# Decoder block with self-attention, cross-attention, feed-forward and mixture of experts

A Trainium2 kernel in raw Bass, and a series of changes to it. Each change is traced through the code, then its result is given.

The kernel runs as a series of phases over 8 batches of 256 tokens, each phase a block in which Tensor, Scalar, Vector, Pool and Sync have their own instruction streams. Query projections and self-attention key projections are copied to `xf`, split into three bf16 parts by Vector and Pool, and stored to DRAM, from where the attention phases load them into `QP` and `KP`. Attention walks eight head pairs per batch through a software pipeline: `cross_plan` or `self_plan` lists what each engine does in a step and how many pairs ahead each piece runs. PSUM banks serve as rings for grains and scores, while `PO`, `PX` and `PM` hold sums, prepared rounds and maxima. Semaphore counts, many with a starting value, order the reuse of slots and banks.

## The inputs

The reference program's inputs, by name, type and shape:

~~~text
x: float32 [8, 256, 128]
ctx_1024: float32 [8, 1601, 128]
mask_Bx1x1xS2_ff0: float32 [8, 1, 1, 1601]
L0_attn_Wq: float32 [128, 128]
L0_attn_Wk: float32 [128, 128]
L0_attn_Wv: float32 [128, 128]
L0_attn_Wo: float32 [128, 128]
L0_attn_rel_emb: float32 [32, 16]
L0_xattn_cq_w: float32 [128, 128]
L0_xattn_cq_b: float32 [128]
L0_xattn_ck_w: float32 [128, 128]
L0_xattn_ck_b: float32 [128]
L0_xattn_cv_w: float32 [128, 128]
L0_xattn_cv_b: float32 [128]
L0_xattn_co_w: float32 [128, 128]
L0_xattn_co_b: float32 [128]
L0_xattn_co_g: float32 [128]
L0_xattn_co_be: float32 [128]
L0_xattn_sq_w: float32 [128, 128]
L0_xattn_sq_b: float32 [128]
L0_xattn_sk_w: float32 [128, 128]
L0_xattn_sk_b: float32 [128]
L0_xattn_sv_w: float32 [128, 128]
L0_xattn_sv_b: float32 [128]
L0_xattn_so_w: float32 [128, 128]
L0_xattn_so_b: float32 [128]
L0_xattn_so_g: float32 [128]
L0_xattn_so_be: float32 [128]
L0_xattn_fi_w: float32 [128, 512]
L0_xattn_fi_b: float32 [512]
L0_xattn_fo_w: float32 [512, 128]
L0_xattn_fo_b: float32 [128]
L0_xattn_fo_g: float32 [128]
L0_xattn_fo_be: float32 [128]
L0_ffn_w_gate: float32 [128, 8]
L0_ffn_w_gate_up: float32 [8, 128, 1024]
L0_ffn_w_down: float32 [8, 512, 128]
~~~

## The kernel

This version passes the check below. Parts that the changes do not touch are left out, as marked.

~~~python
import numpy as np
import concourse.bass as bass
from concourse import mybir
from contextlib import ExitStack
F32 = mybir.dt.float32
BF16 = mybir.dt.bfloat16
U32 = mybir.dt.uint32
ALU = mybir.AluOpType
ACT = mybir.ActivationFunctionType
AX = mybir.AxisListType
B, S, D = 8, 256, 128
H, HD = 16, 8
NCTX = 1601
TOK = B * S
NT = TOK // 128
QT = S // 128
PAIRS = H // 2
TERMS_Q = (0, 0, 0, 1, 1, 2)
TERMS_K = (0, 1, 2, 0, 1, 0)
TROWS = 2 * HD
ROW_M, ROW_MASK = TROWS * len(TERMS_Q), TROWS * len(TERMS_Q) + 3
K_RUNS = ((0, 3), (3 * TROWS, 2), (5 * TROWS, 1))
ONES = float(np.array([0x3F803F80], np.uint32).view(np.float32)[0])
SCALE = float(HD) ** -0.5
FF = 512
FT = FF // 128
E = 8
EPS = 1e-5
NBUCKET = 32
NREL = 2 * S - 1
BW = S + 128
CTX_TILES = (NCTX + 127) // 128
LAST_BATCH = B - 1
# ... lines 34 to 44 left out
class Build:
# ... lines 46 to 50 left out
    def sb(self, name, shape, dt=F32, stack=None):
        self.names += 1
        return (stack or self.stack).enter_context(self.nc.sbuf_tensor(f"{name}_{self.names}", shape, dt))
    def sem(self, name, stack):
        self.names += 1
        if not self.sems:
            stack.callback(self.clear)
        self.sems.append(self.nc.alloc_semaphore(f"{name}_{self.names}"))
        return self.sems[-1]
# ... lines 60 to 63 left out
def allocate(k):
# ... lines 65 to 83 left out
    k.BANK = [k.stack.enter_context(nc.psum_tensor(f"bank{i}", [128, 512], F32)) for i in range(8)]
    k.RING = [bank[:, :] for bank in k.BANK]
    k.PO, k.PX = k.BANK[6], k.BANK[7]
    def dram(name, shape, dt):
        return nc.dram_tensor(name, shape, dt, kind="Internal")
# ... lines 89 to 94 left out
ROW = {n: i for i, n in enumerate(["cv_b", "co_b", "co_g", "co_be", "sv_b", "so_b", "so_g", "so_be",
                                   "fo_b", "fo_g", "fo_be"])}
COL = {"cq": 0, "ck": 1, "sq": 2, "sk": 3, "fi": 4}
WQ = {"A": 0, "C": 2, "S": 4}
def permuted(ap):
    return ap.rearrange("a (p s d) -> a s d p", p=PAIRS, s=2)
def zeros(k, shape):
    return bass.AP(tensor=k.ins["zeros"].tensor, offset=0, ap=[[0, n] for n in shape] + [[1, TOK // 2]])
def phase_setup(k):
    nc, I = k.nc, k.ins
    with ExitStack() as st:
# ... lines 106 to 124 left out
        loads = [(k.X[:, :, :], I["x"].rearrange("b (q p) d -> p (b q) d", p=128)),
# ... lines 126 to 131 left out
                 (k.FO[:, :, :], I["fo_w"].rearrange("(f p) n -> p f n", p=128)),
                 (k.ROWS[:, :, :], I["row_vectors"].unsqueeze(0).broadcast_to([128, len(ROW), D]))]
        n_loads = 16 * len(loads)
        @block.sync
        def _(sp):
            for dst, src in loads:
                sp.dma_start(dst, src).then_inc(loaded, 16)
            sp.wait_ge(dve, 11)
            sp.dma_start(k.dU.ap().rearrange("a h n -> h a n"), fu[:, :, :]).then_inc(stored, 16)
            sp.dma_start(k.dV.ap(), fv[:, :]).then_inc(stored, 16)
            sp.wait_ge(filled, 3)
            sp.dma_start(k.QP[ROW_M:ROW_M + 3, :, :, :].rearrange("r p s n -> r (p s) n").bitcast(F32),
                         zeros(k, [3, 2 * PAIRS])).then_inc(stored, 16)
            sp.wait_ge(stored, 48)
        @block.gpsimd
        def _(pl):
            nc.gpsimd.memset(k.QP[96:128, :, :, :].bitcast(F32), ONES).then_inc(filled, 1)
            nc.gpsimd.memset(k.KP[96:128, :, :].bitcast(F32), 0.0).then_inc(filled, 1)
            pl.wait_ge(filled, 2)
            nc.gpsimd.memset(k.KP[96:99, :, :].bitcast(F32), ONES).then_inc(filled, 1)
        @block.vector
        def _(v):
            nc.vector.memset(k.HALF[:, :], -0.5)
            nc.vector.memset(k.QP[0:96, :, :, :].bitcast(F32), 0.0)
            v.wait_ge(loaded, n_loads)
            nc.vector.tensor_copy(k.ID[:, :], const[:, 0:128])
            nc.vector.tensor_copy(k.SEL[:, :], const[:, 256:])
            for i in range(4):
                nc.vector.tensor_copy(k.WQK[:, 2 + i, :].rearrange("a (s d p) -> a s d p", s=2, d=HD),
                                      permuted(qk[:, i, :])).then_inc(dve, 1)
            nc.vector.tensor_copy(k.FLIP[:, :], const[:, 128:256])
            nc.vector.tensor_copy(k.IDB[:, :], const[:, 0:128]).then_inc(dve, 1)
            for i in range(4):
# ... lines 165 to 191 left out
        def _(pe):
            pe.wait_ge(loaded, n_loads)
            for i in range(2):
                nc.tensor.matmul(k.RING[i][0:H, 0:NREL], emb[:, :], hot[:, i, :],
                                 start=True, stop=True).then_inc(table, 1)
            for i in range(4):
                last = nc.tensor.transpose(k.RING[2][:, 128 * i:128 * (i + 1)], raw[:, i, :], const[:, 0:128])
            last.then_inc(w_t, 1)
            pe.wait_ge(dve, 6)
            for i in range(8):
                last = nc.tensor.matmul(k.RING[3][:, i:i + 1], prow[0:1, i, :], const[0:1, 0:1],
                                        start=True, stop=True)
            last.then_inc(bias_t, 1)
def phase_norm(k, src, dst, then_transpose=True):
    nc = k.nc
    with ExitStack() as st:
# ... lines 208 to 216 left out
        def _(v):
            for t in range(NT):
                nc.vector.bn_stats(k.STAT[:, t, :], src[:, t, :]).then_inc(stats, 1)
            for t in range(NT):
                v.wait_ge(stats, t + 1)
                nc.vector.bn_aggr(k.MV[:, t, :], k.STAT[:, t, :]).then_inc(meanvar, 1)
            v.wait_ge(meanvar, NT)
            nc.vector.tensor_scalar(k.RSTD[:, :], k.MV[:, :, 1], EPS, None, ALU.add).then_inc(eps_added, 1)
            v.wait_ge(rstd, 1)
            for t in range(NT):
                nc.vector.tensor_scalar(dst[:, t, :], src[:, t, :], k.MV[:, t, 0:1], k.RSTD[:, t:t + 1],
                                        ALU.subtract, ALU.mult).then_inc(normed, 1)
        @block.gpsimd
        def _(pl):
            pl.wait_ge(eps_added, 1)
            nc.gpsimd.tensor_tensor(k.RSTD[:, :], k.RSTD[:, :], k.HALF[:, :], ALU.pow).then_inc(rstd, 1)
        @block.tensor
        def _(pe):
            for g in range(NT // 4):
                pe.wait_ge(normed, 4 * (g + 1))
                for j in range(4):
                    last = nc.tensor.transpose(k.RING[g][:, 128 * j:128 * (j + 1)], dst[:, 4 * g + j, :], k.ID[:, :])
                last.then_inc(turned, 1)
        @block.scalar
        def _(act):
            for g in range(NT // 4):
                act.wait_ge(turned, g + 1)
                nc.scalar.activation(k.XT[:, 512 * g:512 * (g + 1)], k.RING[g], ACT.Copy)
def split_parts(eng, ns, sem, base, parts, x):
    ns.tensor_copy(parts[0], x).then_inc(sem, 1)
    eng.wait_ge(sem, base + 1)
    ns.tensor_tensor(x, x, parts[0], ALU.subtract).then_inc(sem, 1)
    eng.wait_ge(sem, base + 2)
    ns.tensor_copy(parts[1], x).then_inc(sem, 1)
    eng.wait_ge(sem, base + 3)
    ns.tensor_tensor(parts[2], x, parts[1], ALU.subtract).then_inc(sem, 1)
def phase_projections(k, name, bq, bk, bv, keys):
    nc = k.nc
    wq, n = WQ[name], {"A": 0, "C": 1, "S": 2}[name]
    items = [(what, c) for c in range(4) for what in ("qk" if keys else "q")]
    with ExitStack() as st:
        xf = k.sb("xf", [128, 4, 512], stack=st)
        parts = k.sb("parts", [128, 2, 3, TOK], BF16, stack=st)
        mask = k.sb("mask", [B, NCTX], stack=st) if name == "C" else None
        mparts = k.sb("mparts", [B, 3, NCTX], BF16, stack=st) if name == "C" else None
        projected = k.sem("projected", st)
        copied = k.sem("copied", st)
        split = [k.sem("split_even", st), k.sem("split_odd", st)]
        v_ready = k.sem("v_ready", st)
        stored = k.sem("stored", st)
        mask_in = k.sem("mask_in", st)
        mask_split = k.sem("mask_split", st)
        block = st.enter_context(nc.Block())
        @block.tensor
        def _(pe):
            for i, (what, c) in enumerate(items):
                if i >= 4:
                    pe.wait_ge(copied, i - 3)
                nc.tensor.matmul(k.RING[4 + i % 4], k.WQK[:, wq + (what == "k"), :], k.XT[:, 512 * c:512 * (c + 1)],
                                 start=True, stop=True).then_inc(projected, 1)
            for g in range(NT // 4 if keys else 0):
                for j in range(4):
                    t = 4 * g + j
                    last = nc.tensor.matmul(k.RING[g][:, 128 * j:128 * (j + 1)], k.XT[:, 128 * t:128 * (t + 1)],
                                            k.WVO[:, wq, :], start=True, stop=True)
                last.then_inc(v_ready, 1)
        @block.scalar
        def _(act):
            for i, (what, c) in enumerate(items):
                act.wait_ge(projected, i + 1)
                if i >= 4:
                    act.wait_ge(split[i % 2], 4 * (i // 2 - 1))
                bias = (bq if what == "q" else bk)
                nc.scalar.activation(xf[:, i % 4, :], k.RING[4 + i % 4], ACT.Identity,
                                     bias=k.COLS[:, bias:bias + 1] if bias is not None else 0.0,
                                     scale=SCALE if what == "q" else 1.0).then_inc(copied, 1)
        def split_items(eng, ns, odd):
            for i, (what, c) in enumerate(items):
                if i % 2 == odd:
                    eng.wait_ge(copied, i + 1)
                    split_parts(eng, ns, split[odd], 4 * (i // 2),
                                [parts[:, int(what == "k"), a, 512 * c:512 * (c + 1)] for a in range(3)], xf[:, i % 4, :])
        @block.vector
        def _(v):
            split_items(v, nc.vector, 0)
            for g in range(NT // 4 if keys else 0):
                v.wait_ge(v_ready, g + 1)
                src = k.RING[g].rearrange("p (t d) -> p t d", t=4)
                if bv is None:
                    nc.vector.tensor_copy(k.VN[:, 4 * g:4 * g + 4, :], src)
                else:
                    nc.vector.tensor_tensor(k.VN[:, 4 * g:4 * g + 4, :], src,
                                            k.ROWS[:, bv:bv + 1, :].broadcast_to([128, 4, D]), ALU.add)
            if name == "C":
                v.wait_ge(mask_in, 16)
                split_parts(v, nc.vector, mask_split, 0, [mparts[:, a, :] for a in range(3)], mask[:, :])
        @block.gpsimd
        def _(pl):
            split_items(pl, nc.gpsimd, 1)
        @block.sync
        def _(sp):
            if name == "C":
                sp.dma_start(mask[:, :], k.ins["mask"].rearrange("b x y n -> (b x y) n")).then_inc(mask_in, 16)
            made = 0
            if name != "A":
                sp.dma_start(k.QP[ROW_M:ROW_M + 3, :, :, :].rearrange("r p s n -> r (p s) n").bitcast(F32),
                         zeros(k, [3, 2 * PAIRS])).then_inc(stored, 16)
                made += 1
            if name == "S":
                sp.dma_start(k.KP[ROW_MASK:ROW_MASK + 3, :, :].bitcast(F32), zeros(k, [3, PAIRS])).then_inc(stored, 16)
                made += 1
            for i, (what, c) in enumerate(items):
                sp.wait_ge(split[i % 2], 4 * (i // 2 + 1))
                dram = (k.dQ if what == "q" else k.dK)[n].ap().rearrange("a s d p n -> (s d p) a n")
                sp.dma_start(dram[:, :, 512 * c:512 * (c + 1)],
                             parts[:, int(what == "k"), :, 512 * c:512 * (c + 1)]).then_inc(stored, 16)
                made += 1
            if name == "C":
                sp.wait_ge(mask_split, 4)
                sp.dma_start(k.dMask.ap(), mparts[:, :, :]).then_inc(stored, 16)
                made += 1
            sp.wait_ge(stored, 16 * made)
def phase_load_bias(k):
    nc = k.nc
    with ExitStack() as st:
        flipped = [t[:, :, :].bitcast(BF16).rearrange("p t d -> p (t d)")[:, 0:H // 2 * BW] for t in (k.Y, k.CA)]
        loaded, turned, taken = k.sem("loaded", st), k.sem("turned", st), k.sem("taken", st)
# ... lines 344 to 347 left out
        def _(sp):
            for half in range(2):
                src = bass.AP(tensor=k.dV.ap().tensor, offset=half * H // 2 * NREL,
                              ap=[[1, 128], [NREL, H // 2], [1, BW]])
                sp.dma_start(flipped[half].rearrange("p (h c) -> p h c", h=H // 2), src).then_inc(loaded, 16)
            for a in range(3):
                src = bass.AP(tensor=k.dU.ap().tensor, offset=a * H * NREL, ap=[[1, 128], [NREL, H], [1, BW]])
                sp.dma_start(k.U[:, a, :, :], src).then_inc(loaded, 16)
            sp.wait_ge(loaded, 80)
        @block.tensor
        def _(pe):
            pe.wait_ge(loaded, 80)
            for i, (half, a) in enumerate(pieces):
                if i >= 2:
                    pe.wait_ge(taken, i - 1)
                nc.tensor.matmul(k.RING[i % 2], k.FLIP[:, :], flipped[half][:, a:a + 512], start=True, stop=True).then_inc(turned, 1)
        @block.scalar
        def _(act):
            for i, (half, a) in enumerate(pieces):
                act.wait_ge(turned, i + 1)
                o = half * (H // 2 * BW) + a
                nc.scalar.copy(out[:, o:o + 512], k.RING[i % 2]).then_inc(taken, 1)
def ring_slot(i, size, period):
    if i >= size:
        return i % size, size
    return i, i + period - max(n for n in range(period) if n % size == i)
def cross_plan(p):
    T, G, LEAD = CTX_TILES, 4 * QT * 2, 3
    rounds = {1: [("T", i, 0) for i in range(4)], 2: [("K", i, 0) for i in range(4)],
              3: [("V", 0, 0), ("V", 1, 0)], 4: [("V", 2, 0), ("V", 3, 0)]}.get(p, [])
    rounds = [("norm", 0, 0)] + rounds[:2] + [("m", 0, 2)] + rounds[2:]
    plan = []
    for j in range(T):
        t = j + LEAD
        plan.append(("s", t % T, 1 + t // T))
        if j % 2 == 0 and j // 2 < len(rounds):
            plan.append(rounds[j // 2])
        if j % 2 == 1 or j == T - 1:
            plan.append(("v", j // 2, 1))
        plan += [("g", g, 3) for g in range(G * j // T, G * (j + 1) // T)]
    return plan + [("o", 0, 1), ("neg", 0, 3)]
def self_plan(p):
    return [("norm", 0, 0), ("s", 0, 2), ("s", 1, 2), ("v", 0, 1), ("o", 0, 1), ("g", 0, 5), ("m", 0, 3), ("g", 1, 5),
            ("neg", 0, 5)]
def phase_attention(k, name):
    nc = k.nc
    cross, bias = name == "C", name == "A"
    T = CTX_TILES if cross else QT
    N = NCTX if cross else S
    rows = [min(128, N - 128 * t) for t in range(T)]
    CW = (NCTX + 3) // 4
    chunks = [(c * CW, min(CW, N - c * CW)) for c in range(4)]
    grains = ([(s, qt, a, w) for s in range(2) for qt in range(QT) for a, w in chunks]
              if cross else [(s, None, 0, N) for s in range(2)])
    G = len(grains)
    NV = (T + 1) // 2
    NP = 8 if cross else 4
    GRAIN_BANKS, SCORE_BANKS, PM = (k.BANK[0:3], k.BANK[3:6], k.PX) if cross else (k.BANK[0:2], k.BANK[3:6], k.BANK[2])
    NG = len(GRAIN_BANKS)
    EARLY = 3 if cross else 5
    fours = [list(range(t, min(t + 4, T))) for t in range(0, T, 4)]
    LOADS = len(K_RUNS) + 1
    QK_LOADS = 2 * len(TERMS_Q) + (0 if cross else len(K_RUNS))
    EXP0, PV0, READ0, ONE, SPLIT0, MT0 = 8, 8, 8, 1, 16, 4
    with ExitStack() as st:
        VP = k.sb("VP", [128, PAIRS, T, 2, HD + 1], stack=st)
        PT = k.sb("PT", [128, NP, 2 * S], stack=st) if cross else k.XT[:, :].rearrange("p (r n) -> p r n", r=NP)
        OT = k.sb("OT", [128, 2, S], stack=st)
        MG = k.sb("MG", [128, 4, 4, 4], stack=st)
        MN = k.sb("MN", [128, 4, 4], stack=st)
        MP = k.sb("MP", [128, 4, 4, 3], BF16, stack=st)
        REC = k.sb("REC", [128, QT, 2], stack=st)
        TOUCH = k.sb("TOUCH", [1, 8], stack=st)
        ZERO = k.sb("ZERO", [128, 1], stack=st)
        JUNK = k.sb("JUNK", [128, 4, S], BF16, stack=st) if bias else None
        if cross:
            CN = k.sb("CN", [128, T, D], stack=st)
            CT = k.sb("CT", [128, T * 128], stack=st)
            KF = k.sb("KF", [128, 2, CW], stack=st)
            KPARTS = k.sb("KPARTS", [128, 3, N], BF16, stack=st)
        def sem(n):
            return k.sem(n, st)
        m_ready, m_read = sem("m_ready"), sem("m_read")
        neg_ready, max_split, m_turned, m_rows = sem("neg_ready"), sem("max_split"), sem("m_turned"), sem("m_rows")
        s_ready, exp_done, pv_done = sem("s_ready"), sem("exp_done"), sem("pv_done")
        o_read, sums_turned, rec_done, sums_done = sem("o_read"), sem("sums_turned"), sem("rec_done"), sem("sums_done")
        qk_in = sem("qk_in")
        vp_ready, psum_cleared, vp_cleared = sem("vp_ready"), sem("psum_cleared"), sem("vp_cleared")
        vn_cleared = sem("vn_cleared")
        if cross:
            ctx_in, ctx_turned, ctx_t_taken = sem("ctx_in"), sem("ctx_turned"), sem("ctx_t_taken")
            k_made, k_taken, k_split, k_stored = sem("k_made"), sem("k_taken"), sem("k_split"), sem("k_stored")
            v_made, v_taken = sem("v_made"), sem("v_taken")
            kp_in = [sem(f"kp_in{p}") for p in range(PAIRS)]
        block = st.enter_context(nc.Block())
        def units(b, p, per, extra=0):
            return b * (PAIRS * per) + (p * per + extra)
        def shift(b, p, by):
            return (b, p + by) if p + by < PAIRS else (b + 1, p + by - PAIRS)
        def plan(b, p, last):
            items = []
            for what, i, ahead in (cross_plan(p) if cross else self_plan(p)):
# ... lines 450 to 454 left out
            return items
        def all_steps(eng, step):
            for p in range(-EARLY, 0):
                step(0, p, False)
# ... lines 459 to 467 left out
        def _(pe):
            pe.sem_inc(pv_done, PV0)
            pe.sem_inc(m_turned, MT0)
            px_user = {}
            def px_round(user, bank="PX"):
                if bank in px_user:
                    pe.wait_ge(*px_user[bank])
                px_user[bank] = user
            def keys(p, b, a, n):
# ... lines 477 to 479 left out
            def grain(b, p, g):
                s, qt, a, w = grains[g]
                slot, ago = ring_slot(p * G + g, NG, PAIRS * G)
                bank = GRAIN_BANKS[slot]
                pe.wait_ge(m_read, units(b, p, G, g - ago + 1 + READ0))
                if p == 0 and g == 0:
                    pe.wait_ge(qk_in, b * (16 * QK_LOADS) + 16 * QK_LOADS)
                if cross:
                    if g == 0:
# ... lines 489 to 497 left out
            def score_tile(b, p, t):
                if t == 0:
                    pe.wait_ge(m_rows, units(b, p, 1, 1))
                slot, ago = ring_slot(p * T + t, 3, PAIRS * T)
                bank = SCORE_BANKS[slot]
                pe.wait_ge(exp_done, units(b, p, T, t - ago + 1 + EXP0))
                n = rows[t]
                last = nc.tensor.matmul(bank[0:n, :], keys(p, b, 128 * t, n),
# ... lines 506 to 512 left out
            def values(b, p, i):
                tiles = [t for t in (2 * i, 2 * i + 1) if t < T]
                pe.wait_ge(exp_done, units(b, p, T, tiles[-1] + 1 + EXP0))
                if i == 0:
                    pe.wait_ge(o_read, units(b, p, 1, ONE))
                    pe.wait_ge(vp_ready, units(b, p, 1, 1))
                for t in tiles:
                    for s in range(2):
# ... lines 521 to 525 left out
            def max_rows(b, p):
                pe.wait_ge(max_split, units(b, p, 4, 4 + SPLIT0))
                px_round((m_rows, units(b, p, 1, 1)), "PX" if cross else "PM")
                out = PM[:, :].bitcast(BF16)
# ... lines 530 to 532 left out
            def head_sums(b, p):
                pe.wait_ge(o_read, units(b, p, 1, 1 + ONE))
                px_round((sums_done, units(b, p, 1, 1 + ONE)))
                for qt in range(QT):
# ... lines 537 to 539 left out
            def prepare(b, what, i):
# ... lines 541 to 556 left out
                else:
                    px_round((v_taken, done))
                    for j, t in enumerate(fours[i]):
                        m = rows[t]
                        last = nc.tensor.matmul(k.PX[0:m, 128 * j:128 * (j + 1)], CT[:, 128 * t:128 * t + m],
                                                k.WVO[:, WQ["C"], :], start=True, stop=True)
                    last.then_inc(v_made, 1)
            run = {"s": score_tile, "v": values, "g": grain, "m": lambda b, p, i: max_rows(b, p),
                   "norm": lambda b, p, i: head_sums(b, p)}
            def step(b, p, last):
                if p == 0:
                    if cross:
                        px_user["PX"] = (m_rows, units(b, 1, 1, 1))
                    else:
                        px_user["PX"], px_user["PM"] = (sums_done, units(b, 0, 1, ONE)), (m_rows, units(b, 2, 1, 1))
                for what, i, ub, up in plan(b, p, last):
                    if what in run:
                        run[what](ub, up, i)
                    elif what in ("T", "K", "V"):
                        prepare(ub, what, i)
            pe.wait_ge(psum_cleared, 2)
            for what, i in first_rounds:
                prepare(0, what, i)
            all_steps(pe, step)
        @block.scalar
        def _(act):
            act.sem_inc(exp_done, EXP0)
            act.sem_inc(o_read, ONE)
            def exponentials(b, p, t):
                act.wait_ge(s_ready, units(b, p, T, t + 1))
                unit, tile = divmod(p * T + t - NP, T)
                act.wait_ge(pv_done, b * (PAIRS * NV) + (unit * NV + tile // 2 + 1 + PV0))
                n = rows[t]
                nc.scalar.activation(PT[0:n, (p * T + t) % NP, :],
                                     SCORE_BANKS[ring_slot(p * T + t, 3, PAIRS * T)[0]][0:n, :],
                                     ACT.Exp).then_inc(exp_done, 1)
            def place_maxima(b, p):
                act.wait_ge(m_turned, units(b, p, 1, 1 + MT0))
                nc.scalar.copy(k.QP[ROW_M:ROW_M + 3, p, :, bass.ds(b * S, S)],
                               PM[:, :].bitcast(BF16)[ROW_M:ROW_M + 3, 0:2 * S].rearrange("r (s n) -> r s n", s=2)
                               ).then_inc(m_rows, 1)
            def read_sums(b, p):
                act.wait_ge(pv_done, units(b, p, NV, NV + PV0))
                act.wait_ge(sums_turned, units(b, p, 1, 0) + 1)
                nc.scalar.copy(OT[:, p % 2, :], k.PO[:, 0:S]).then_inc(o_read, 1)
            def take(b, what, i):
                if what == "T":
                    act.wait_ge(ctx_turned, b * 4 + (i + 1))
                    w = min(512, N - 512 * i)
                    nc.scalar.copy(CT[:, 512 * i:512 * i + w], k.PX[:, 0:w]).then_inc(ctx_t_taken, 1)
                else:
                    act.wait_ge(k_made, b * 4 + (i + 1))
                    act.wait_ge(k_split, b * 16 + (4 * (i - 1) + SPLIT0))
                    a, w = chunks[i]
                    nc.scalar.activation(KF[:, i % 2, 0:w], k.PX[:, 0:w], ACT.Identity,
                                         bias=k.COLS[:, COL["ck"]:COL["ck"] + 1]).then_inc(k_taken, 1)
            run = {"s": exponentials, "m": lambda b, p, i: place_maxima(b, p), "o": lambda b, p, i: read_sums(b, p)}
            def step(b, p, last):
                for what, i, ub, up in plan(b, p, last):
                    if what in run:
                        run[what](ub, up, i)
                    elif what in ("T", "K"):
                        take(ub, what, i)
            for what, i in first_rounds:
                if what != "V":
                    take(0, what, i)
            all_steps(act, step)
        @block.vector
        def _(v):
            v.sem_inc(m_read, READ0)
            v.sem_inc(sums_done, ONE)
            v.sem_inc(sums_turned, 1)
            nc.vector.memset(k.PO[:, :], 0.0).then_inc(psum_cleared, 1)
            nc.vector.memset(k.PX[:, :], 0.0).then_inc(psum_cleared, 1)
            def maxima(b, p, g):
                s, qt, a, w = grains[g]
                bank = GRAIN_BANKS[ring_slot(p * G + g, NG, PAIRS * G)[0]]
                if g == 0:
                    v.wait_ge(max_split, units(b, p, 4, SPLIT0 - 12))
                v.wait_ge(m_ready, units(b, p, G, g + 1))
                if cross:
                    nc.vector.tensor_reduce(MG[:, p % 4, 2 * s + qt, g % 4:g % 4 + 1], bank[:, 0:w],
# ... lines 639 to 651 left out
            def negate(b, p):
                v.wait_ge(m_read, units(b, p, G, G + READ0))
                if cross:
                    nc.vector.tensor_reduce(MN[:, p % 4, :], MG[:, p % 4, :, :], AX.X, ALU.max,
# ... lines 656 to 659 left out
            def divide(b, p):
                v.wait_ge(sums_turned, units(b, p, 1, 1 + 1))
                sums = k.PX[:, 0:32 * QT].rearrange("p (q c) -> p q c", q=QT)[:, :, 0:2 * (HD + 1)]
                sums = sums.rearrange("p q (s c) -> p q s c", s=2)
                nc.vector.reciprocal(REC[:, :, :], sums[:, :, :, HD]).then_inc(rec_done, 1)
                v.wait_ge(rec_done, units(b, p, 1, 1))
                out = k.CA[:, bass.ds(b * QT, QT), 16 * p:16 * (p + 1)].rearrange("p q (s c) -> p q s c", s=2)
                nc.vector.tensor_tensor(out, sums[:, :, :, 0:HD],
                                        REC[:, :, :].unsqueeze(3).broadcast_to([128, QT, 2, HD]),
                                        ALU.mult).then_inc(sums_done, 1)
            def take_values(b, i, first=False):
                v.wait_ge(v_made, b * 4 + (i + 1))
# ... lines 672 to 693 left out
        def _(pl):
# ... lines 695 to 699 left out
            def copy(out, x):
                zero = ZERO[:, :]
                while len(zero.shape) < len(x.shape):
                    zero = zero.unsqueeze(1)
                return nc.gpsimd.tensor_tensor(out, x, zero.broadcast_to(list(x.shape)), ALU.add)
            def split_maxima(b, p):
                pl.wait_ge(neg_ready, units(b, p, 1, 1))
                pl.wait_ge(m_turned, units(b, p, 1, MT0 - 3))
                x, parts = MN[:, p % 4, :], [MP[:, p % 4, :, a] for a in range(3)]
                copy(parts[0], x).then_inc(max_split, 1)
                pl.wait_ge(max_split, units(b, p, 4, 1 + SPLIT0))
                nc.gpsimd.tensor_tensor(x, x, parts[0], ALU.subtract).then_inc(max_split, 1)
                pl.wait_ge(max_split, units(b, p, 4, 2 + SPLIT0))
                copy(parts[1], x).then_inc(max_split, 1)
                pl.wait_ge(max_split, units(b, p, 4, 3 + SPLIT0))
                nc.gpsimd.tensor_tensor(parts[2], x, parts[1], ALU.subtract).then_inc(max_split, 1)
            def split_keys(b, i):
                pl.wait_ge(k_taken, b * 4 + (i + 1))
                a, w = chunks[i]
                x, parts, done = KF[:, i % 2, 0:w], [KPARTS[:, j, a:a + w] for j in range(3)], SPLIT0 - 4 + 4 * i
                copy(parts[0], x).then_inc(k_split, 1)
                pl.wait_ge(k_split, b * 16 + (done + 1))
                nc.gpsimd.tensor_tensor(x, x, parts[0], ALU.subtract).then_inc(k_split, 1)
                pl.wait_ge(k_split, b * 16 + (done + 2))
                copy(parts[1], x).then_inc(k_split, 1)
                pl.wait_ge(k_split, b * 16 + (done + 3))
                nc.gpsimd.tensor_tensor(parts[2], x, parts[1], ALU.subtract).then_inc(k_split, 1)
            def place_values(b, p):
                if cross:
                    copy(VP[:, p, :, :, 0:HD], k.VN[:, 0:T, 16 * p:16 * (p + 1)].rearrange("p t (s c) -> p t s c", s=2)
                         ).then_inc(vp_ready, 1)
# ... lines 731 to 733 left out
            def step(b, p, last):
                if p == PAIRS - 2 and not last:
                    if cross:
                        pl.wait_ge(v_taken, b * 4 + 8)
                    pl.wait_ge(pv_done, units(b, PAIRS - 2, NV, NV + PV0))
                    for slot in range(PAIRS - 1):
                        place_values(b + 1, slot)
                if p == PAIRS - 1 and not last:
                    pl.wait_ge(pv_done, units(b, PAIRS - 1, NV, NV + PV0))
                    place_values(b + 1, PAIRS - 1)
                for what, i, ub, up in plan(b, p, last):
# ... lines 745 to 760 left out
        def _(sp):
            which = {"A": 0, "C": 1, "S": 2}[name]
            dQ, dK = (d[which].ap().rearrange("a s d p n -> (a s d) p n") for d in (k.dQ, k.dK))
            def load_batch(b):
                tokens = bass.ds(b * S, S)
                if not cross:
                    for r, parts in K_RUNS:
                        sp.dma_start(k.KP[r:r + TROWS * parts, :, tokens],
                                     dK[0:TROWS * parts, :, tokens]).then_inc(qk_in, 16)
                for t, part in enumerate(TERMS_Q):
                    for s in range(2):
                        r, src = TROWS * t + HD * s, TROWS * part + HD * s
                        sp.dma_start(k.QP[r:r + HD, :, s, tokens], dQ[src:src + HD, :, tokens]).then_inc(qk_in, 16)
            if not cross:
                with sp.Fori(0, B) as b:
                    load_batch(b)
                    sp.wait_ge(qk_in, b * (16 * QK_LOADS) + 16 * QK_LOADS)
                return
            ctx = k.ins["ctx"].rearrange("b n d -> (b n) d")
            dC = k.dC.ap().rearrange("b a s d p n -> (b a s d) p n")
            dM = k.dMask.ap().rearrange("b a n -> (b a) n")
            full = NCTX // 128
            per_batch = 3 * TROWS
            def load_context(b):
                sp.dma_start(CN[:, 0:full, :], ctx[bass.ds(b * NCTX, full * 128), :]
                             .rearrange("(t p) d -> p t d", p=128)).then_inc(ctx_in, 16)
                sp.dma_start(CN[0:rows[full], full, :],
                             ctx[bass.ds(b * NCTX + full * 128, rows[full]), :]).then_inc(ctx_in, 16)
            def store_parts(b):
                sp.wait_ge(k_split, b * 16 + (16 + SPLIT0 - 4))
                for a in range(3):
                    sp.dma_start(dC[bass.ds(b * per_batch + TROWS * a, TROWS), :, :].rearrange("r p n -> (r p) n"),
                                 KPARTS[:, a, :]).then_inc(k_stored, 16)
                sp.wait_ge(k_stored, b * 48 + 48)
            def load_keys(b, p):
                for r, parts in K_RUNS:
                    sp.dma_start(k.KP[r:r + TROWS * parts, p, 0:N],
                                 dC[bass.ds(b * per_batch, TROWS * parts), p, :]).then_inc(kp_in[p], 16)
                sp.dma_start(k.KP[ROW_MASK:ROW_MASK + 3, p, 0:N], dM[bass.ds(b * 3, 3), :]).then_inc(kp_in[p], 16)
            load_context(0)
            load_batch(0)
            store_parts(0)
            for p in range(PAIRS):
                load_keys(0, p)
            with sp.Fori(0, LAST_BATCH) as b:
                sp.wait_ge(ctx_turned, b * 4 + 4)
                load_context(b + 1)
                sp.wait_ge(qk_in, b * (16 * QK_LOADS) + 16 * QK_LOADS)
                load_batch(b + 1)
                store_parts(b + 1)
                for p in range(PAIRS):
                    sp.wait_ge(s_ready, units(b, p, T, T))
                    load_keys(b + 1, p)
def phase_output(k, o_weight, o_bias, residual, gain, beta, ffn=False):
    nc = k.nc
    with ExitStack() as st:
        CT = k.sb("CT", [128, 2, 512], stack=st)
        GE = k.sb("GE", [128, 2, FT, 512], stack=st) if ffn else None
        HS = k.sb("HS", [128, NT, D], stack=st)
        SQ = k.sb("SQ", [128, NT], stack=st)
# ... lines 821 to 824 left out
        NG = NT // 4
        block = st.enter_context(nc.Block())
        @block.tensor
        def _(pe):
# ... lines 829 to 862 left out
            if gain is not None:
                for g in range(NG):
                    pe.wait_ge(done, g + 1)
                    for j in range(4):
                        last = nc.tensor.transpose(k.RING[g][:, 128 * j:128 * (j + 1)], k.Y[:, 4 * g + j, :], k.ID[:, :])
                    last.then_inc(turned, 1)
        @block.scalar
        def _(act):
            for g in range(NG):
                if ffn:
                    if g >= 2:
                        act.wait_ge(projected, g - 1)
                    for f in range(FT):
                        i = FT * g + f
                        act.wait_ge(ca_turned, i + 1)
                        nc.scalar.activation(GE[:, g % 2, f, :], k.RING[i % 4], ACT.Gelu,
                                             bias=k.COLS[:, COL["fi"] + f:COL["fi"] + f + 1]).then_inc(ca_taken, 1)
                else:
                    act.wait_ge(ca_turned, g + 1)
                    if g >= 2:
                        act.wait_ge(projected, g - 1)
                    nc.scalar.copy(CT[:, g % 2, :], k.RING[g % 2]).then_inc(ca_taken, 1)
            if gain is not None:
                for g in range(NG):
                    act.wait_ge(turned, g + 1)
                    nc.scalar.copy(k.XT[:, 512 * g:512 * (g + 1)], k.RING[g])
        @block.vector
        def _(v):
# ... lines 891 to 904 left out
            if gain is not None:
# ... lines 906 to 911 left out
                for g in range(NG):
# ... lines 913 to 921 left out
                    nc.vector.tensor_tensor(k.Y[:, four, :], HS[:, four, :],
                                            k.ROWS[:, beta:beta + 1, :].broadcast_to([128, 4, D]),
                                            ALU.add).then_inc(done, 1)
                if ffn:
                    v.wait_ge(done, NG)
                    nc.vector.tensor_tensor(k.X[:, :, :], k.X[:, :, :], k.Y[:, :, :], ALU.add)
        @block.gpsimd
        def _(pl):
            if gain is not None:
                pl.wait_ge(eps_added, 1)
                nc.gpsimd.tensor_tensor(k.RSTD[:, :], k.RSTD[:, :], k.HALF[:, :], ALU.pow).then_inc(rstd, 1)
def phase_experts(k):
    nc = k.nc
    CH = 4
    with ExitStack() as st:
        WG = k.sb("WG", [128, E], stack=st)
        WU = k.sb("WU", [128, 2, 2 * FF], stack=st)
        WD = k.sb("WD", [128, 2, FT, D], stack=st)
        LG = k.sb("LG", [128, NT, E], stack=st)
        TOP = k.sb("TOP", [128, NT, 8], stack=st)
        IDX = k.sb("IDX", [128, NT, 8], U32, stack=st)
        IDXF = k.sb("IDXF", [128, NT, 2], stack=st)
        IOTA = k.sb("IOTA", [128, E], stack=st)
        ONE1 = k.sb("ONE1", [128, NT, E], stack=st)
        ONE2 = k.sb("ONE2", [128, NT, E], stack=st)
        MX = k.sb("MX", [128, NT], stack=st)
        DEN = k.sb("DEN", [128, NT], stack=st)
        SI = k.sb("SI", [128, 4, 512], stack=st)
        AC = k.sb("AC", [128, 2, FT, 512], stack=st)
# ... lines 951 to 954 left out
        Z = 4
# ... lines 956 to 958 left out
        PER = CH * FT
        @block.sync
        def _(sp):
            sp.dma_start(WG[:, :], k.ins["w_gate"]).then_inc(small_in, 16)
            sp.dma_start(IOTA[:, :], k.ins["iota"]).then_inc(small_in, 16)
            def load(e, slot):
                sp.dma_start(WU[:, slot, :], gu[bass.ds(e * D, D), :]).then_inc(w_in[slot], 16)
                sp.dma_start(WD[:, slot, :, :],
                             dn[bass.ds(e * FF, FF), :].rearrange("(f p) n -> p f n", p=128)).then_inc(w_in[slot], 16)
            load(0, 0)
            load(1, 1)
            with sp.Fori(0, E // 2 - 1) as i:
                for slot in range(2):
                    sp.wait_ge(down, i * (2 * CH) + CH * (slot + 1))
                    load(i * 2 + (slot + 2), slot)
            sp.wait_ge(added, E * CH + Z)
            sp.dma_start(k.out.rearrange("b (q p) d -> p (b q) d", p=128), k.X[:, :, :]).then_inc(out_done, 16)
            sp.wait_ge(out_done, 16)
        @block.tensor
        def _(pe):
            pe.wait_ge(small_in, 32)
            for t in range(NT):
                last = nc.tensor.matmul(k.PX[:, E * t:E * (t + 1)], k.XT[:, 128 * t:128 * (t + 1)], WG[:, :],
                                        start=True, stop=True)
            last.then_inc(logits, 1)
            def up(e, slot, c):
                for f in range(FT):
                    i = e * PER + (c * FT + f)
                    pe.wait_ge(silu_done, i - 1 + Z)
                    nc.tensor.matmul(k.RING[f % 2], WU[:, slot, 128 * f:128 * (f + 1)], k.XT[:, 512 * c:512 * (c + 1)],
                                     start=True, stop=True).then_inc(g_made, 1)
                    pe.wait_ge(act_done, i - 1 + Z)
                    nc.tensor.matmul(k.RING[2 + f % 2], WU[:, slot, FF + 128 * f:FF + 128 * (f + 1)],
                                     k.XT[:, 512 * c:512 * (c + 1)], start=True, stop=True).then_inc(u_made, 1)
            def down_products(e, slot, c):
                pe.wait_ge(act_done, e * PER + (c * FT + FT + Z))
                pe.wait_ge(added, e * CH + (c - 1 + Z))
                for j in range(4):
                    for f in range(FT):
                        last = nc.tensor.matmul(k.RING[4 + c % 2][:, 128 * j:128 * (j + 1)],
                                                AC[:, c % 2, f, 128 * j:128 * (j + 1)], WD[:, slot, f, :],
                                                start=(f == 0), stop=(f == FT - 1))
                last.then_inc(down, 1)
                return last
            with pe.Fori(0, E // 2) as i:
                for slot in range(2):
                    e = i * 2 + slot
                    pe.wait_ge(w_in[slot], i * 32 + 32)
                    up(e, slot, 0)
                    for c in range(CH):
                        if c + 1 < CH:
                            up(e, slot, c + 1)
                        down_products(e, slot, c)
        @block.scalar
        def _(act):
            act.sem_inc(silu_done, Z)
            act.wait_ge(step, 2)
            nc.scalar.activation(LG[:, :, :], LG[:, :, :], ACT.Exp).then_inc(exp_done, 1)
            with act.Fori(0, E) as e:
                for c in range(CH):
                    for f in range(FT):
                        i = e * PER + (c * FT + f)
                        act.wait_ge(g_made, i + 1)
                        act.wait_ge(act_done, i - 3 + Z)
                        nc.scalar.activation(SI[:, f, :], k.RING[f % 2], ACT.Silu).then_inc(silu_done, 1)
# ... lines 1024 to 1124 left out
def kernel(**inputs):
# ... lines 1126 to 1132 left out
    for name, a in data.items():
        arrays[f"in_{name}"] = a
        ins[name] = nc.dram_tensor(f"in_{name}", a.shape, _mybir.dt.from_np(a.dtype), kind="ExternalInput").ap()
    out = nc.dram_tensor("out", (B, S, D), F32, kind="ExternalOutput").ap()
# ... lines 1137 to 1140 left out
~~~

## The check

Each version is built for the chip and then run in the instruction-level simulator with its race detector on. The run must end, and the outputs must be finite and agree with the reference within bounds. A version can fail by a data race (a PSUM bank conflict among them), a semaphore race, a deadlock, NaN or inf, wrong values, a read of memory that it has not written, or a refusal by the build. The simulator fills memory that was never written with NaN and refuses most reads of bytes that still belong to an earlier tile.

## Change 1, to the kernel above

This one passes the check and is taken as given; some later changes start from it.

~~~diff
--- before.py
+++ after.py
@@ -254,6 +254,8 @@
     nc = k.nc
     wq, n = WQ[name], {"A": 0, "C": 1, "S": 2}[name]
     items = [(what, c) for c in range(4) for what in ("qk" if keys else "q")]
+    owner = [int(i % 4 == 3) for i in range(len(items))]
+    turn = [owner[:i + 1].count(owner[i]) for i in range(len(items))]
     with ExitStack() as st:
         xf = k.sb("xf", [128, 4, 512], stack=st)
         parts = k.sb("parts", [128, 2, 3, TOK], BF16, stack=st)
@@ -261,7 +263,7 @@
         mparts = k.sb("mparts", [B, 3, NCTX], BF16, stack=st) if name == "C" else None
         projected = k.sem("projected", st)
         copied = k.sem("copied", st)
-        split = [k.sem("split_even", st), k.sem("split_odd", st)]
+        split = [k.sem("split_v", st), k.sem("split_pool", st)]
         v_ready = k.sem("v_ready", st)
         stored = k.sem("stored", st)
         mask_in = k.sem("mask_in", st)
@@ -285,16 +287,16 @@
             for i, (what, c) in enumerate(items):
                 act.wait_ge(projected, i + 1)
                 if i >= 4:
-                    act.wait_ge(split[i % 2], 4 * (i // 2 - 1))
+                    act.wait_ge(split[owner[i - 4]], 4 * turn[i - 4])
                 bias = (bq if what == "q" else bk)
                 nc.scalar.activation(xf[:, i % 4, :], k.RING[4 + i % 4], ACT.Identity,
                                      bias=k.COLS[:, bias:bias + 1] if bias is not None else 0.0,
                                      scale=SCALE if what == "q" else 1.0).then_inc(copied, 1)
-        def split_items(eng, ns, odd):
+        def split_items(eng, ns, which):
             for i, (what, c) in enumerate(items):
-                if i % 2 == odd:
+                if owner[i] == which:
                     eng.wait_ge(copied, i + 1)
-                    split_parts(eng, ns, split[odd], 4 * (i // 2),
+                    split_parts(eng, ns, split[which], 4 * (turn[i] - 1),
                                 [parts[:, int(what == "k"), a, 512 * c:512 * (c + 1)] for a in range(3)], xf[:, i % 4, :])
         @block.vector
         def _(v):
@@ -326,7 +328,7 @@
                 sp.dma_start(k.KP[ROW_MASK:ROW_MASK + 3, :, :].bitcast(F32), zeros(k, [3, PAIRS])).then_inc(stored, 16)
                 made += 1
             for i, (what, c) in enumerate(items):
-                sp.wait_ge(split[i % 2], 4 * (i // 2 + 1))
+                sp.wait_ge(split[owner[i]], 4 * turn[i])
                 dram = (k.dQ if what == "q" else k.dK)[n].ap().rearrange("a s d p n -> (s d p) a n")
                 sp.dma_start(dram[:, :, 512 * c:512 * (c + 1)],
                              parts[:, int(what == "k"), :, 512 * c:512 * (c + 1)]).then_inc(stored, 16)
@@ -373,9 +375,9 @@
     return i, i + period - max(n for n in range(period) if n % size == i)
 def cross_plan(p):
     T, G, LEAD = CTX_TILES, 4 * QT * 2, 3
-    rounds = {1: [("T", i, 0) for i in range(4)], 2: [("K", i, 0) for i in range(4)],
-              3: [("V", 0, 0), ("V", 1, 0)], 4: [("V", 2, 0), ("V", 3, 0)]}.get(p, [])
-    rounds = [("norm", 0, 0)] + rounds[:2] + [("m", 0, 2)] + rounds[2:]
+    rounds = {1: [("T", i, 0) for i in range(4)], 2: [("K", 0, 0), ("K", 1, 0)],
+              3: [("K", 2, 0), ("K", 3, 0)], 4: [("V", 0, 0), ("V", 1, 0)], 5: [("V", 2, 0), ("V", 3, 0)]}.get(p, [])
+    rounds = [("norm", 0, 0), ("m", 0, 2)] + rounds
     plan = []
     for j in range(T):
         t = j + LEAD
@@ -387,8 +389,8 @@
         plan += [("g", g, 3) for g in range(G * j // T, G * (j + 1) // T)]
     return plan + [("o", 0, 1), ("neg", 0, 3)]
 def self_plan(p):
-    return [("norm", 0, 0), ("s", 0, 2), ("s", 1, 2), ("v", 0, 1), ("o", 0, 1), ("g", 0, 5), ("m", 0, 3), ("g", 1, 5),
-            ("neg", 0, 5)]
+    return [("s", 0, 2), ("s", 1, 2), ("v", 0, 1), ("g", 0, 6), ("m", 0, 4), ("norm", 0, 0), ("o", 0, 1), ("g", 1, 6),
+            ("neg", 0, 6)]
 def phase_attention(k, name):
     nc = k.nc
     cross, bias = name == "C", name == "A"
@@ -404,11 +406,11 @@
     NP = 8 if cross else 4
     GRAIN_BANKS, SCORE_BANKS, PM = (k.BANK[0:3], k.BANK[3:6], k.PX) if cross else (k.BANK[0:2], k.BANK[3:6], k.BANK[2])
     NG = len(GRAIN_BANKS)
-    EARLY = 3 if cross else 5
+    EARLY = 3 if cross else 6
     fours = [list(range(t, min(t + 4, T))) for t in range(0, T, 4)]
     LOADS = len(K_RUNS) + 1
     QK_LOADS = 2 * len(TERMS_Q) + (0 if cross else len(K_RUNS))
-    EXP0, PV0, READ0, ONE, SPLIT0, MT0 = 8, 8, 8, 1, 16, 4
+    EXP0, PV0, READ0, ONE, SPLIT0, MT0 = 8, 8, 8, 1, 20, 4
     with ExitStack() as st:
         VP = k.sb("VP", [128, PAIRS, T, 2, HD + 1], stack=st)
         PT = k.sb("PT", [128, NP, 2 * S], stack=st) if cross else k.XT[:, :].rearrange("p (r n) -> p r n", r=NP)
@@ -423,7 +425,7 @@
         if cross:
             CN = k.sb("CN", [128, T, D], stack=st)
             CT = k.sb("CT", [128, T * 128], stack=st)
-            KF = k.sb("KF", [128, 2, CW], stack=st)
+            KF = k.sb("KF", [128, 4, CW], stack=st)
             KPARTS = k.sb("KPARTS", [128, 3, N], BF16, stack=st)
         def sem(n):
             return k.sem(n, st)
@@ -568,7 +570,7 @@
                     if cross:
                         px_user["PX"] = (m_rows, units(b, 1, 1, 1))
                     else:
-                        px_user["PX"], px_user["PM"] = (sums_done, units(b, 0, 1, ONE)), (m_rows, units(b, 2, 1, 1))
+                        px_user["PX"], px_user["PM"] = (sums_done, units(b, 0, 1, ONE)), (m_rows, units(b, 3, 1, 1))
                 for what, i, ub, up in plan(b, p, last):
                     if what in run:
                         run[what](ub, up, i)
@@ -772,9 +774,10 @@
                         r, src = TROWS * t + HD * s, TROWS * part + HD * s
                         sp.dma_start(k.QP[r:r + HD, :, s, tokens], dQ[src:src + HD, :, tokens]).then_inc(qk_in, 16)
             if not cross:
-                with sp.Fori(0, B) as b:
-                    load_batch(b)
+                load_batch(0)
+                with sp.Fori(0, B - 1) as b:
                     sp.wait_ge(qk_in, b * (16 * QK_LOADS) + 16 * QK_LOADS)
+                    load_batch(b + 1)
                 return
             ctx = k.ins["ctx"].rearrange("b n d -> (b n) d")
             dC = k.dC.ap().rearrange("b a s d p n -> (b a s d) p n")
~~~

## Change 2, on top of change 1

~~~diff
--- before.py
+++ after.py
@@ -382,8 +382,8 @@
     for j in range(T):
         t = j + LEAD
         plan.append(("s", t % T, 1 + t // T))
-        if j % 2 == 0 and j // 2 < len(rounds):
-            plan.append(rounds[j // 2])
+        if j % 2 == 0 and 0 < j <= 2 * len(rounds):
+            plan.append(rounds[j // 2 - 1])
         if j % 2 == 1 or j == T - 1:
             plan.append(("v", j // 2, 1))
         plan += [("g", g, 3) for g in range(G * j // T, G * (j + 1) // T)]
@@ -570,7 +570,7 @@
                     if cross:
                         px_user["PX"] = (m_rows, units(b, 1, 1, 1))
                     else:
-                        px_user["PX"], px_user["PM"] = (sums_done, units(b, 0, 1, ONE)), (m_rows, units(b, 3, 1, 1))
+                        px_user["PX"], px_user["PM"] = (sums_done, units(b, 0, 1, ONE)), (m_rows, units(b, 2, 1, 1))
                 for what, i, ub, up in plan(b, p, last):
                     if what in run:
                         run[what](ub, up, i)
@@ -718,7 +718,7 @@
             def split_keys(b, i):
                 pl.wait_ge(k_taken, b * 4 + (i + 1))
                 a, w = chunks[i]
-                x, parts, done = KF[:, i % 2, 0:w], [KPARTS[:, j, a:a + w] for j in range(3)], SPLIT0 - 4 + 4 * i
+                x, parts, done = KF[:, i, 0:w], [KPARTS[:, j, a:a + w] for j in range(3)], SPLIT0 - 4 + 4 * i
                 copy(parts[0], x).then_inc(k_split, 1)
                 pl.wait_ge(k_split, b * 16 + (done + 1))
                 nc.gpsimd.tensor_tensor(x, x, parts[0], ALU.subtract).then_inc(k_split, 1)
~~~

The change starts the rounds of `cross_plan` one slot later, seeds `px_user["PM"]` with unit 2 of `m_rows`, and indexes `KF` by `i` in `split_keys`. Two things are to be checked: whether `take` and `split_keys` address the same `KF` slot for every chunk, and whether the seeded `m_rows` count covers the last `max_rows` written to `PM` before the batch's first.

`take` copies chunk `i` to `KF[:, i % 2, 0:w]`, so the four chunks land in slots 0, 1, 0, 1. `split_keys` now reads `KF[:, i, 0:w]`, slots 0, 1, 2, 3 of the `[128, 4, CW]` allocation. Chunks 0 and 1 agree. For chunk 2 Pool waits for `k_taken` at 4b + 3, which shows the chunk copied, but into slot 0. `copy(parts[0], x)` then reads slot 2, where `take` never puts anything. Those bytes are whatever an earlier tensor left there, and the simulator refuses the read. On a chip, key columns from 802 on would be split from stale data.

With `("m", 0, 4)` the last `max_rows` before step 0 is unit (b, 3), while the seed 8b + 3 names unit (b, 2), one short. The gap is covered: `values` for unit (b, 1), earlier in step 0, waits for `o_read` at 8b + 2, which is `read_sums` of (b, 0), and Scalar's strict FIFO queue holds that behind `place_maxima` of (b, 3). The `KF` read is what fails.

Verdict: it reads memory that it has not written, or goes out of bounds.

Result: the version read memory that it had not written, or went out of bounds.

~~~text
RuntimeError: Attempt to read data for sbuf tensor KF_136 (id: 68) accessed memory that's potentially conflicting with
  - UQ_58 (line 53, 
~~~

## Change 3, on top of change 1

~~~diff
--- before.py
+++ after.py
@@ -382,8 +382,8 @@
     for j in range(T):
         t = j + LEAD
         plan.append(("s", t % T, 1 + t // T))
-        if j % 2 == 0 and j // 2 < len(rounds):
-            plan.append(rounds[j // 2])
+        if j % 2 == 0 and 0 < j <= 2 * len(rounds):
+            plan.append(rounds[j // 2 - 1])
         if j % 2 == 1 or j == T - 1:
             plan.append(("v", j // 2, 1))
         plan += [("g", g, 3) for g in range(G * j // T, G * (j + 1) // T)]
@@ -608,9 +608,9 @@
                     nc.scalar.copy(CT[:, 512 * i:512 * i + w], k.PX[:, 0:w]).then_inc(ctx_t_taken, 1)
                 else:
                     act.wait_ge(k_made, b * 4 + (i + 1))
-                    act.wait_ge(k_split, b * 16 + (4 * (i - 1) + SPLIT0))
+                    act.wait_ge(k_split, b * 16 + (4 * (i - 3) + SPLIT0 - 4))
                     a, w = chunks[i]
-                    nc.scalar.activation(KF[:, i % 2, 0:w], k.PX[:, 0:w], ACT.Identity,
+                    nc.scalar.activation(KF[:, i, 0:w], k.PX[:, 0:w], ACT.Identity,
                                          bias=k.COLS[:, COL["ck"]:COL["ck"] + 1]).then_inc(k_taken, 1)
             run = {"s": exponentials, "m": lambda b, p, i: place_maxima(b, p), "o": lambda b, p, i: read_sums(b, p)}
             def step(b, p, last):
@@ -718,7 +718,7 @@
             def split_keys(b, i):
                 pl.wait_ge(k_taken, b * 4 + (i + 1))
                 a, w = chunks[i]
-                x, parts, done = KF[:, i % 2, 0:w], [KPARTS[:, j, a:a + w] for j in range(3)], SPLIT0 - 4 + 4 * i
+                x, parts, done = KF[:, i, 0:w], [KPARTS[:, j, a:a + w] for j in range(3)], SPLIT0 - 4 + 4 * i
                 copy(parts[0], x).then_inc(k_split, 1)
                 pl.wait_ge(k_split, b * 16 + (done + 1))
                 nc.gpsimd.tensor_tensor(x, x, parts[0], ALU.subtract).then_inc(k_split, 1)
~~~

The change starts the rounds of `cross_plan` one slot later, indexes `KF` by chunk in `take` and `split_keys`, and lowers the count of `k_split` that `take` awaits. Two things are to be checked: whether that `k_split` count shows the previous contents of the `KF` slot fully split, and whether every round still fits in the plan, with `max_rows` ahead of the `score_tile` that needs its `m_rows`.

`SPLIT0` is 20 here, and `split_keys` awaits `SPLIT0 - 4 + 1` after its very first increment, so `k_split` starts at 16 and gains 4 per chunk. `take` now awaits 16b + 4(i - 3) + 16, which is 16b + 4i + 4. Slot `i` last held chunk `i` of batch b - 1, and once that chunk is split the count is 16 + 16(b - 1) + 4(i + 1), the same number. In batch 0 the largest count awaited is 16, the starting value, and all four slots are fresh. `take` and `split_keys` both address `KF[:, i, 0:w]`, and the allocation has four slots.

`rounds` holds at most six entries: `norm`, `m` and four of `T`. They now sit at j = 2, 4, 6, 8, 10, 12, and j runs to 12 because `CTX_TILES` is 13, so none is dropped. `("m", 0, 2)` falls at j = 4. The score tile that awaits its `m_rows` is `("s", 0, 2)`, produced at t = 13, j = 10. Tensor and Scalar walk the same list, so `max_rows` and `place_maxima` both come first.

Verdict: it passes the check.

Result: the version passed the check.

## Change 4, to the kernel above

~~~diff
--- before.py
+++ after.py
@@ -139,7 +139,7 @@
             sp.wait_ge(dve, 11)
             sp.dma_start(k.dU.ap().rearrange("a h n -> h a n"), fu[:, :, :]).then_inc(stored, 16)
             sp.dma_start(k.dV.ap(), fv[:, :]).then_inc(stored, 16)
-            sp.wait_ge(filled, 3)
+            sp.wait_ge(filled, 4)
             sp.dma_start(k.QP[ROW_M:ROW_M + 3, :, :, :].rearrange("r p s n -> r (p s) n").bitcast(F32),
                          zeros(k, [3, 2 * PAIRS])).then_inc(stored, 16)
             sp.wait_ge(stored, 48)
@@ -152,7 +152,7 @@
         @block.vector
         def _(v):
             nc.vector.memset(k.HALF[:, :], -0.5)
-            nc.vector.memset(k.QP[0:96, :, :, :].bitcast(F32), 0.0)
+            nc.vector.memset(k.QP[0:96, :, :, :].bitcast(F32), 0.0).then_inc(filled, 1)
             v.wait_ge(loaded, n_loads)
             nc.vector.tensor_copy(k.ID[:, :], const[:, 0:128])
             nc.vector.tensor_copy(k.SEL[:, :], const[:, 256:])
@@ -774,7 +774,6 @@
             if not cross:
                 with sp.Fori(0, B) as b:
                     load_batch(b)
-                    sp.wait_ge(qk_in, b * (16 * QK_LOADS) + 16 * QK_LOADS)
                 return
             ctx = k.ins["ctx"].rearrange("b n d -> (b n) d")
             dC = k.dC.ap().rearrange("b a s d p n -> (b a s d) p n")
@@ -805,7 +804,6 @@
             with sp.Fori(0, LAST_BATCH) as b:
                 sp.wait_ge(ctx_turned, b * 4 + 4)
                 load_context(b + 1)
-                sp.wait_ge(qk_in, b * (16 * QK_LOADS) + 16 * QK_LOADS)
                 load_batch(b + 1)
                 store_parts(b + 1)
                 for p in range(PAIRS):
~~~

The change makes the Vector memset of `QP[0:96]` increment `filled`, raises Sync's wait on it to 4, and removes Sync's `qk_in` waits from both batch loops. Two things are to be checked: whether Pool's `filled` wait for 2 still implies its own `KP[96:128]` memset has finished, and whether a batch's `qk_in` count is reached only once that batch's loads have landed.

Pool sets `QP[96:128]` to `ONES` and clears `KP[96:128]`, each adding 1 to `filled`, then runs `pl.wait_ge(filled, 2)` before `KP[96:99]` is set to `ONES`. Vector's memset of `QP[0:96]` now adds 1 as well, with no wait ahead of it and nothing ordering it against Pool. Pool's `QP` memset plus Vector's already make 2, so the count no longer stands for the `KP[96:128]` memset. The check rejects this ambiguous wait. These memsets alone would not harm a chip: the Trainium skill's GPSIMD page says a core starts the next Pool instruction once its share of the last is finished, and the same core owns rows 96 to 98 in both. Sync's wait for 4 needs all four increments and holds.

Without Sync's `qk_in` waits, loads of batch b + 1 may be in flight beside those of batch b on one semaphore, so batch b's count can fill early. That second fault is real, but it lies in the attention phases, which use the `QP` and `KP` that `phase_setup` is still filling here.

Verdict: it fails with a semaphore race.

Result: the version failed with a semaphore race.

~~~text
SemaphoreRace: Pool (I-74) waits for semaphore $106 filled_38 >= 2, which can be met by Pool (I-71) (incremented it to 1), Pool (I-72) (incremented it to 2) and also by Pool (I-71) (incremented it to 1), DVE (I-78) (incremented it to 3): on hardware the wait may pass after either.
~~~

## Change 5, to the kernel above

~~~diff
--- before.py
+++ after.py
@@ -387,8 +387,8 @@
         plan += [("g", g, 3) for g in range(G * j // T, G * (j + 1) // T)]
     return plan + [("o", 0, 1), ("neg", 0, 3)]
 def self_plan(p):
-    return [("norm", 0, 0), ("s", 0, 2), ("s", 1, 2), ("v", 0, 1), ("o", 0, 1), ("g", 0, 5), ("m", 0, 3), ("g", 1, 5),
-            ("neg", 0, 5)]
+    return [("s", 0, 2), ("s", 1, 2), ("v", 0, 1), ("g", 0, 6), ("m", 0, 4), ("norm", 0, 0), ("o", 0, 1), ("g", 1, 6),
+            ("neg", 0, 6)]
 def phase_attention(k, name):
     nc = k.nc
     cross, bias = name == "C", name == "A"
@@ -404,7 +404,7 @@
     NP = 8 if cross else 4
     GRAIN_BANKS, SCORE_BANKS, PM = (k.BANK[0:3], k.BANK[3:6], k.PX) if cross else (k.BANK[0:2], k.BANK[3:6], k.BANK[2])
     NG = len(GRAIN_BANKS)
-    EARLY = 3 if cross else 5
+    EARLY = 3 if cross else 6
     fours = [list(range(t, min(t + 4, T))) for t in range(0, T, 4)]
     LOADS = len(K_RUNS) + 1
     QK_LOADS = 2 * len(TERMS_Q) + (0 if cross else len(K_RUNS))
@@ -772,9 +772,10 @@
                         r, src = TROWS * t + HD * s, TROWS * part + HD * s
                         sp.dma_start(k.QP[r:r + HD, :, s, tokens], dQ[src:src + HD, :, tokens]).then_inc(qk_in, 16)
             if not cross:
-                with sp.Fori(0, B) as b:
-                    load_batch(b)
+                load_batch(0)
+                with sp.Fori(0, B - 1) as b:
                     sp.wait_ge(qk_in, b * (16 * QK_LOADS) + 16 * QK_LOADS)
+                    load_batch(b + 1)
                 return
             ctx = k.ins["ctx"].rearrange("b n d -> (b n) d")
             dC = k.dC.ap().rearrange("b a s d p n -> (b a s d) p n")
~~~

The change reorders `self_plan` with longer leads, raises `EARLY` to 6 for the self-attention phases, and drops Sync's wait after their last `load_batch`. Two things are to be checked: whether the `m_rows` count seeded in `px_user["PM"]` covers the last unit written to `PM` before each batch's first step, and whether the four slots of `MN` and `MP` are released before units at the new leads reuse them.

`("m", 0, 4)` makes unit (b, 3) the last one in `PM` before step 0 of batch b, and step 0 writes (b, 4). The seed stays `units(b, 2, 1, 1)`, 8b + 3, which covers units up to (b, 2). Ahead of `m` in step 0 stands `("v", 0, 1)`: `values` for (b, 1) waits for `o_read` at 8b + 2. As `o_read` starts at 1, that is `read_sums` of (b, 0), which Scalar issues one step earlier, after `place_maxima` of (b, 3). The Trainium skill's PSUM page gives Scalar a strict FIFO queue, so `PM` has been read.

`max_split` starts at 16 and gains 4 per unit. `maxima` at g = 0 awaits 32b + 4p + 4, so unit p - 4, the previous user of slot `p % 4` in `MN`, is split. `split_maxima` awaits `m_turned` at 8b + p + 1 from a start of 4, so that unit's `MP` has been turned. At step p, unit p + 6 needs unit p + 2, which was split at step p - 4 and turned at step p - 2, so no wait closes a circle.

Verdict: it passes the check.

Result: the version passed the check.

## Change 6, on top of change 3

~~~diff
--- before.py
+++ after.py
@@ -292,11 +292,11 @@
                 nc.scalar.activation(xf[:, i % 4, :], k.RING[4 + i % 4], ACT.Identity,
                                      bias=k.COLS[:, bias:bias + 1] if bias is not None else 0.0,
                                      scale=SCALE if what == "q" else 1.0).then_inc(copied, 1)
-        def split_items(eng, ns, which):
+        def split_items(eng, ns, odd):
             for i, (what, c) in enumerate(items):
-                if owner[i] == which:
+                if i % 2 == odd:
                     eng.wait_ge(copied, i + 1)
-                    split_parts(eng, ns, split[which], 4 * (turn[i] - 1),
+                    split_parts(eng, ns, split[odd], 4 * (i // 2),
                                 [parts[:, int(what == "k"), a, 512 * c:512 * (c + 1)] for a in range(3)], xf[:, i % 4, :])
         @block.vector
         def _(v):
@@ -328,7 +328,7 @@
                 sp.dma_start(k.KP[ROW_MASK:ROW_MASK + 3, :, :].bitcast(F32), zeros(k, [3, PAIRS])).then_inc(stored, 16)
                 made += 1
             for i, (what, c) in enumerate(items):
-                sp.wait_ge(split[owner[i]], 4 * turn[i])
+                sp.wait_ge(split[i % 2], 4 * (i // 2 + 1))
                 dram = (k.dQ if what == "q" else k.dK)[n].ap().rearrange("a s d p n -> (s d p) a n")
                 sp.dma_start(dram[:, :, 512 * c:512 * (c + 1)],
                              parts[:, int(what == "k"), :, 512 * c:512 * (c + 1)]).then_inc(stored, 16)
~~~

The change returns `split_items` and Sync's store waits in `phase_projections` to even and odd items, while the Scalar engine's waits keep `owner` and `turn`. Two things are to be checked: whether Scalar's `split[owner[i - 4]]` wait shows item `i - 4` fully split before `xf[:, i % 4, :]` is rewritten, and whether Sync's `split[i % 2]` wait shows all three `parts` of item `i` written before they are stored.

`split_items` now gives Vector items 0, 2, 4, 6 on `split[0]` and Pool items 1, 3, 5, 7 on `split[1]`, four increments each. Scalar still reads `owner` and `turn`. For item 4 it awaits `split[0]` at 4, which is item 0, and that is right. For item 5, `owner[1]` is 0 and `turn[1]` is 2, so it awaits `split[0]` at 8: Vector's items 0 and 2. Slot 1 of `xf` held item 1, which Pool splits on `split[1]`. Vector's item 2 waits for `copied` at 3 and for Vector's own `split[0]` counts, so its progress says nothing of Pool. Scalar's activation may overwrite slot 1 while Pool's last subtract for item 1 still reads it.

Item 7 repeats the fault: `split[1]` at 4 shows item 1, not item 3. Scalar reaches item 5 first.

Sync awaits `split[i % 2]` at `4 * (i // 2 + 1)`, the fourth increment of item `i` on its engine's chain, and that operation writes `parts[2]`. The stores are ordered, and the unordered write of `xf` is a data race.

Verdict: it fails with a data race.

Result: the version failed with a data race.

~~~text
RaceCondition: Single-core race (core 0)
WRITE(xf_47) without proper synchronization with prior op READ(xf_47) which is Pool instruction #13, but this WRITE is only synchronized with Pool instructions through #9.
Prior Instruction I-398 :  PL TensorTensor wait:S[split_pool_52]>=3 out=[dt.bfloat16@parts_48_set+10240:[[12288, 128], [1, 512]]] in=[dt.float32@xf_47_set+512:[[2048, 128], [1, 512]], dt.bfloat16@parts_48_set+8192:[[12288, 128], [1, 512]]] op=AluOpType.subtract  update:S[split_pool_52]++1
Current Instruction I-340 : ACT Activation wait:S[split_v_51]>=8 out=[dt.float32@xf_47_set+512:[[2048, 128], [1, 512]]] in=[dt.float32@bank5_set:[[512, 128], [1, 512]], 0, 1, 0] func=ActivationFunctionType.Identity  update:S[copied_50]++1
~~~

## Change 7, on top of change 3

~~~diff
--- before.py
+++ after.py
@@ -263,7 +263,7 @@
         mparts = k.sb("mparts", [B, 3, NCTX], BF16, stack=st) if name == "C" else None
         projected = k.sem("projected", st)
         copied = k.sem("copied", st)
-        split = [k.sem("split_v", st), k.sem("split_pool", st)]
+        split = [k.sem("split_even", st), k.sem("split_odd", st)]
         v_ready = k.sem("v_ready", st)
         stored = k.sem("stored", st)
         mask_in = k.sem("mask_in", st)
@@ -287,7 +287,7 @@
             for i, (what, c) in enumerate(items):
                 act.wait_ge(projected, i + 1)
                 if i >= 4:
-                    act.wait_ge(split[owner[i - 4]], 4 * turn[i - 4])
+                    act.wait_ge(split[i % 2], 4 * (i // 2 - 1))
                 bias = (bq if what == "q" else bk)
                 nc.scalar.activation(xf[:, i % 4, :], k.RING[4 + i % 4], ACT.Identity,
                                      bias=k.COLS[:, bias:bias + 1] if bias is not None else 0.0,
~~~

The change renames the two `split` semaphores and makes the Scalar engine in `phase_projections` wait on them by item parity, while `split_items` keeps `owner` and `turn`. Two things are to be checked: whether each count awaited on `split[i % 2]` can be reached before item `i` is copied, and whether it shows item `i - 4` split before `xf[:, i % 4, :]` is rewritten.

`split_items` gives Vector items 0, 1, 2, 4, 5, 6 on `split[0]` and Pool items 3 and 7 on `split[1]`, four increments each. Scalar now awaits `split[0]` at 4 for item 4, `split[1]` at 4 for item 5, `split[0]` at 8 for item 6 and `split[1]` at 8 for item 7. The first three can be reached. The fourth needs Pool's item 7, which awaits `copied` at 8, and the eighth increment is the very activation held back: a circle.

Scalar meets another fault before that. For item 5 it rewrites slot 1 of `xf`, which held item 1. Item 1 is Vector's second turn, finished when `split[0]` is 8. What Scalar has awaited by then is `split[0]` at 4, item 0, and `split[1]` at 4, Pool's item 3. Neither covers Vector's last subtract of item 1, which still reads slot 1 after `split[0]` reaches 7. The activation for item 5 is unordered against that read, so a data race arises two items before the circle.

Verdict: it fails with a data race.

Result: the version failed with a data race.

~~~text
RaceCondition: Single-core race (core 0)
WRITE(xf_47) without proper synchronization with prior op READ(xf_47) which is DVE instruction #85, but this WRITE is only synchronized with DVE instructions through #81.
Prior Instruction I-364 : DVE TensorTensor wait:S[split_even_51]>=7 out=[dt.bfloat16@parts_48_set+10240:[[12288, 128], [1, 512]]] in=[dt.float32@xf_47_set+512:[[2048, 128], [1, 512]], dt.bfloat16@parts_48_set+8192:[[12288, 128], [1, 512]]] op=AluOpType.subtract  update:S[split_even_51]++1
Current Instruction I-340 : ACT Activation wait:S[split_odd_52]>=4 out=[dt.float32@xf_47_set+512:[[2048, 128], [1, 512]]] in=[dt.float32@bank5_set:[[512, 128], [1, 512]], 0, 1, 0] func=ActivationFunctionType.Identity  update:S[copied_50]++1
~~~

## Change 8, to the kernel above

~~~diff
--- before.py
+++ after.py
@@ -380,8 +380,8 @@
     for j in range(T):
         t = j + LEAD
         plan.append(("s", t % T, 1 + t // T))
-        if j % 2 == 0 and j // 2 < len(rounds):
-            plan.append(rounds[j // 2])
+        if j % 2 == 0 and 0 < j <= 2 * len(rounds):
+            plan.append(rounds[j // 2 - 1])
         if j % 2 == 1 or j == T - 1:
             plan.append(("v", j // 2, 1))
         plan += [("g", g, 3) for g in range(G * j // T, G * (j + 1) // T)]
@@ -772,9 +772,10 @@
                         r, src = TROWS * t + HD * s, TROWS * part + HD * s
                         sp.dma_start(k.QP[r:r + HD, :, s, tokens], dQ[src:src + HD, :, tokens]).then_inc(qk_in, 16)
             if not cross:
-                with sp.Fori(0, B) as b:
-                    load_batch(b)
+                load_batch(0)
+                with sp.Fori(0, B - 1) as b:
                     sp.wait_ge(qk_in, b * (16 * QK_LOADS) + 16 * QK_LOADS)
+                    load_batch(b + 1)
                 return
             ctx = k.ins["ctx"].rearrange("b n d -> (b n) d")
             dC = k.dC.ap().rearrange("b a s d p n -> (b a s d) p n")
~~~

The change starts the rounds of `cross_plan` one slot later and drops Sync's wait after the last `load_batch` of the self-attention phases. Two things are to be checked: whether every round still has a slot and `max_rows` still precedes the first `score_tile` that awaits its `m_rows`, and whether each `qk_in` count that `grain` awaits implies that its own batch has landed.

`rounds` is longest for p = 1 and p = 2: `norm`, two preparations, `m`, two more, six in all. The new test `0 < j <= 2 * len(rounds)` places them at j = 2, 4, 6, 8, 10, 12, and j runs to 12 because `CTX_TILES` is 13, so each has a slot. `m` is at j = 8 at its latest position, for p = 1 to 4. With `LEAD` 3, t = 13 falls at j = 10 and yields `("s", 0, 2)`, the score tile that awaits the `m_rows` of the unit two ahead. Tensor and Scalar follow the same list, so `max_rows` and `place_maxima` stand before it on both.

`QK_LOADS` is 12 + 3 = 15 in the self phases, 240 increments per batch. `load_batch(b + 1)` follows `sp.wait_ge(qk_in, ...)` at 240(b + 1), so until batch b is complete only batches 0 to b have been issued. `grain` awaits that same number, which needs every one of those loads. `load_batch(0)` and trips 0 to 6 cover eight batches, each in its own `tokens` columns. The wait for 1920 that Sync drops is still made by `grain` for batch 7.

Verdict: it passes the check.

Result: the version passed the check.
